# A change to a kernel

A Trainium2 kernel in raw Bass. Each change is traced through the code before it is run; then its result is given, and at the end why.

## The inputs

From the reference program:

~~~python
kernel_name = 'mk_adaln_ffn_d1_seqx_r4_66b874'
~~~

The reference program's inputs, by name, type and shape:

~~~text
x: float32 [4, 512, 512]
cond_2048: float32 [4, 512]
L0_cond_W_emb: float32 [512, 1024]
L0_cond_b_emb: float32 [1024]
L0_cond_g_norm: float32 [512]
L0_cond_W_qkv: float32 [512, 1536]
L0_cond_g_q: float32 [32]
L0_cond_g_k: float32 [32]
L0_cond_W_out: float32 [512, 512]
L0_ffn_ln1_w: float32 [512]
L0_ffn_ln2_w: float32 [512]
L0_ffn_kv_d_w: float32 [512, 128]
L0_ffn_q_d_w: float32 [512, 128]
L0_ffn_k_u_w: float32 [128, 256]
L0_ffn_v_u_w: float32 [128, 512]
L0_ffn_q_u_w: float32 [128, 256]
L0_ffn_rope_k_w: float32 [512, 256]
L0_ffn_rope_q_w: float32 [128, 256]
L0_ffn_o_w: float32 [512, 512]
L0_ffn_sh_gate: float32 [512, 256]
L0_ffn_sh_up: float32 [512, 256]
L0_ffn_sh_down: float32 [256, 512]
L0_ffn_r_gate: float32 [7, 512, 256]
L0_ffn_r_up: float32 [7, 512, 256]
L0_ffn_r_down: float32 [7, 256, 512]
L0_ffn_router_w: float32 [512, 7]
L0_ffn_router_b: float32 [7]
~~~

## The kernel

This version passes the check below. Parts that the changes do not touch are left out, as marked.

~~~python
from contextlib import ExitStack
import math
import numpy as np
import concourse.bass as bass
from concourse import mybir
F32 = mybir.dt.float32
F32R = mybir.dt.float32r
I32 = mybir.dt.int32
ALU = mybir.AluOpType
ACT = mybir.ActivationFunctionType
AX = mybir.AxisListType
P = 128
B, S, D = 4, 512, 512
NT, NC = S // P, D // P
H, DH = 16, 32
# ... lines 16 to 18 left out
NE, NR = 8, 7
NI = INNER // P
# ... lines 21 to 24 left out
NEG = -1e30
MAGIC = 0x5F3759DF
XSTACK = 3 * DH
# ... lines 28 to 31 left out
OW = HALF + VW
STEPS_P = 2 * NT
NB = 2 * B
STEPS_H = H * NT
NSTEPS = NB * STEPS_H
# ... lines 37 to 39 left out
GROUP = 4
NX = 2 * GROUP
def phase(k):
    return 1 if k < B else 2
# ... lines 44 to 56 left out
def beside_heads(k):
    i, j, after, at = k - 1, k + 1, k + 2, {}
# ... lines 59 to 64 left out
    for b in (i, k):
        past = STEPS_H * (k - b)
        for p in range(NPR if b >= 0 else 0):
            if not by_turns(b, p):
                keys = [(11, ("sums", b, p))]
                if p % 2:
                    c = p // 2
                    last = b == NB - 1 and by_turns(b, p + 2)
                    wait = 28 if b == NB - 2 and c == NC - 1 else 24
                    keys += [(14, ("inverse", b, c)), (17, ("inverse_out", b, c)), (19, ("inverse_in", b, c)),
                             (22 if last else wait, ("divide", b, c)),
                             (23 if last else wait + 1 if c else 31, ("o_split", b, c))]
                for m, key in keys:
                    if 0 <= STEPS_P * p + m - past < STEPS_H:
                        put((STEPS_P * p + m - past,), [key])
    if i >= 0:
        put((23, 27, 31, 35) if phase(j) == 1 else ((25, 29, 33, 37) if k == NB - 1 else (22, 24, 28, 31)), each("out", i, NT))
        if phase(i) == 2:
# ... lines 83 to 92 left out
    if j < NB and phase(j) == 1:
# ... lines 94 to 108 left out
    if after < NB:
        square, norm, scale = normalize(after)
        if phase(j) == 1:
# ... lines 112 to 142 left out
def steps_of(engine):
    at = {}
    for k in range(NB):
        for m in range(STEPS_H):
            for key in BESIDE[k].get(m, ()):
                at.setdefault(k * STEPS_H + m + later(engine, key), []).append(key)
    assert max(at) < NSTEPS
    return at
LAG_VALUE, LAG_LO, LAG_W2 = 1, 1, -2
ACT_STEPS, DVE_STEPS = steps_of("ACT"), steps_of("DVE")
AFTER = [("back", LAST, NPR - 1), ("turn_o", LAST, NC - 1)] + [("out", LAST, t) for t in range(NT)]
AFTER += [("square2", LAST, t) for t in range(NT)] + [("x2", LAST, c) for c in range(NC)] + [("router", LAST, n) for n in range(2)]
def head_step(M):
    k, m = divmod(M, STEPS_H)
    p, n = divmod(m, STEPS_P)
    return k, p, n % 2, n // 2
def head_of(p, side):
    return p // 2 * HPG + p % 2 + 2 * side
def slot_of(p, side):
    return p % 4 * 2 + side
def max_turn(M):
    p, m = divmod(M + TURN_AHEAD, STEPS_P)
    return p if m == 0 and 0 < p < NB * NPR else None
def loads_at(m):
    if m % STEPS_P:
        return ()
    q = m // STEPS_P + 3
    return (q // NPR, q % NPR),
def pair_done(M):
    m = M - (STEPS_P - 1) - LAG - 1
    return m // STEPS_P if m >= 0 and m % STEPS_P == 0 else None
IN_ORDER = list(FIRST) + [("max", 0)]
for M_ in range(NSTEPS):
    IN_ORDER += [("max", max_turn(M_))] if max_turn(M_) else []
    IN_ORDER += BESIDE[M_ // STEPS_H].get(M_ % STEPS_H, [])
# ... lines 178 to 186 left out
NROUTED = (2 * B * S - NR) // P + NR
# ... lines 188 to 195 left out
PAY = 3
SMALL_AT, TILES_AT, TILES_SIZE = 1152, 8160, 24576
WEIGHTS_AT, SBUF_END = TILES_AT + TILES_SIZE, 229344
class Ring:
    def __init__(self, name, sem, banks, no=None):
        self.banks, self.n, self.no = banks, len(banks), no
        self.full = [sem(f"{name}_full{i}") for i in range(self.n)]
        self.free = [sem(f"{name}_free{i}") for i in range(self.n)]
    def item(self, m):
        return self.no[m] if self.no else m
    def bank(self, m):
        return self.banks[self.item(m) % self.n]
    def wait_free(self, eng, m):
        m = self.item(m)
        if m >= self.n:
            eng.wait_ge(self.free[m % self.n], m // self.n)
    def wait_full(self, eng, m):
        m = self.item(m)
        eng.wait_ge(self.full[m % self.n], m // self.n + 1)
    def wait_read(self, eng, m):
        m = self.item(m)
        eng.wait_ge(self.free[m % self.n], m // self.n + 1)
    def filled(self, ins, m):
        ins.then_inc(self.full[self.item(m) % self.n], 1)
    def cleared(self, ins, m):
        ins.then_inc(self.free[self.item(m) % self.n], 1)
def build(nc, x_d, cond_d, wemb_d, bemb_d, gnorm_d, wqkv_d, gq_d, gk_d, wout_d, ln1_d, ln2_d, kvd_d,
# ... lines 223 to 226 left out
    acc_s = dram("acc_s", (B * S + SPARE, D))
    acc2_s = dram("acc2_s", (B * S + SPARE, D))
    x2_s = dram("x2_s", (B * S + SPARE, D))
    by_batch = lambda t: t[0:B * S].rearrange("(b t p) n -> b p t n", t=NT, p=P)
    split_s = dram("split_s", (NG, P, 4, S))
    inv_s = dram("inverse_s", (HPG, S))
    with ExitStack() as ctx:
        sem = lambda name: ctx.enter_context(nc.semaphore(name))
        psum = ctx.enter_context(nc.psum_tensor("psum", [P, 8, 512], F32))
        at = lambda name, where, shape, dt=F32: nc.alloc_sbuf_tensor_at(name, shape, dt, offset=where)
        class Strip:
            def __init__(self, where):
                self.where = where
            def __call__(self, name, shape, dt=F32):
                t = at(name, self.where, shape, dt)
                self.where += -(-math.prod(shape[1:]) * 4 // 32) * 32
                return t
        small = Strip(SMALL_AT)
        ident, identr = small("ident", [P, P]), small("identr", [P, P], F32R)
        below = small("below", [P, P])
        causal = small("causal", [P, S])
        vcol = small("vcol", [P, 38])
        logits = small("logits", [P, B * NT, NE])
        mask = small("mask", [P, P], F32R)
        modall = small("modall", [P, B, 2 * NC])
        gqk = small("gqk", [P, 1])
        sst, rst = small("sst", [P, NT]), small("rst", [P, 2, NT])
        sst2, rst2 = small("sst2", [P, NT]), small("rst2", [P, 2, NT])
        rsh = small("rsh", [P, 2, NT * 2 * H])
        nmax, rden = small("nmax", [P, 2, 2 * NT]), small("prob_sums", [P, HPG * NT])
        rwh, rwl = small("rwh", [P, NC, NE], F32R), small("rwl", [P, NC, NE], F32R)
        rb = small("rb", [P, NE])
        row_of = small("row_of_slot", [P, NROUTED], I32)
        w_of = small("weight_of_slot", [P, NROUTED])
        expert_of = small("expert_of_tile", [P, NROUTED], I32)
        assert small.where <= TILES_AT
        heads_ = Strip(TILES_AT)
# ... lines 264 to 281 left out
        kqh, kql = second("kq_hi", [P, 2, S], F32R), second("kq_lo", [P, 2, S], F32R)
# ... lines 283 to 289 left out
        split = rest("split", [P, 4, S], F32R)
        probs = rest("probs", [P, NX, S])
        vals = [rest(f"vals{n}", [P, NT, H, VW]) for n in range(2)]
        vs = rest("vs", [P, 2, S])
        stack = rest("stack", [P, 2, NSTK, S], F32R)
        oh, ol = rest("o_hi", [P, NC, S], F32R), rest("o_lo", [P, NC, S], F32R)
        raw, inv = rest("o_chunk", [P, 2, S]), rest("inverse_sums", [P, S])
        oc = at("o_by_tokens", rest.where - 4 * S, [P, NT, P])
        ev = rest("o_pair", [P, S])
        mrow = rest("max_rows", [P, P], F32R)
        yt = rest("yt", [P, NT, D])
        xh, xl = rest("xh", [P, NC, S], F32R), rest("xl", [P, NC, S], F32R)
        junk = rest("junk", [P, S])
# ... lines 303 to 306 left out
        wemb = at("w_emb", rest.where - 4 * (2 * NT * RD + NT * 2 * H + S + 2 * NC * S), [P, NC, 2 * D])
# ... lines 308 to 325 left out
        best, low = work("best", [P, 2, B * NT]), work("lowest", [P, B * NT])
        wsum, wtop = work("wsum", [P, 2, B * NT]), work("wtop", [P, 2, B * NT])
        count_i, tiles_i = work("count_int", [P, NE], I32), work("tiles_int", [P, NE], I32)
        ends = [work(f"tile_ends{i}", [P, 8 + NE]) for i in range(3)]
        slot = work("slot", [P, 2, B * NT])
        slot_i, part_i = work("slot_int", [P, 2, B * NT], I32), work("part_int", [P, 2, 2, B * NT], I32)
        part = work("part", [P, 2, 2, B * NT])
        ones = work("ones", [P, P])
        upto, tok1 = work("upto", [P, P]), work("token_plus_1", [P, B * NT])
        ef, rf, rtmp = work("expert_f", [P, NROUTED]), work("row_f", [P, NROUTED]), work("row_tmp", [P, NROUTED])
        assert work.where <= last_.where - ew_size * (2 * NR - 1)
        final = Strip(WEIGHTS_AT)
        sum2, sum1 = final("second_sums", [P, B, NT, D]), final("first_sums", [P, B, NT, D])
        v_ld, v2_ld = sem("vectors_loaded"), sem("small_tables_loaded")
        c_ok, r_ok, m_ok = sem("constants_ready"), sem("rounded_constants_ready"), sem("vals_and_stack_set")
        ones_ok = sem("ones_set")
        step = sem("dve_steps")
        vT, wemb_ld, mod_mm = sem("vectors_turned"), sem("w_emb_loaded"), sem("modulation_product")
        rw_ok, rw_hi, rw_lo = (sem(f"router_weights_{x}") for x in ("scaled", "hi", "lo"))
        spare_set = sem("spare_rows_set")
        w1_ld = [sem(f"w1_loaded{c}") for c in range(2)]
        w1_hi, w1_lo = sem("w1_hi_ready"), sem("w1_lo_ready")
        o1_ld, o1_id, o1_hi, o1_lo = (sem(f"wout_{x}") for x in ("loaded", "plus_identity", "hi_ready", "lo_ready"))
        w2_ld, w2_sc, w2_hi, w2_lo = (sem(f"w2_{x}") for x in ("loaded", "scaled", "hi_ready", "lo_ready"))
        o2_ld, o2_hi, o2_lo = (sem(f"wo_{x}") for x in ("loaded", "hi_ready", "lo_ready"))
        x_ld, x_sq, x_n = sem("x_loaded"), sem("x_squares"), sem("x_normalized")
        h_sq, h_n = sem("h_squares"), sem("h_normalized")
        hi_ok = sem("hi_of_psum")
        v_ok, v_hi, v_lo = sem("value_ready"), sem("value_hi"), sem("value_lo")
        qk_ok = sem("qk_copied")
        hsq, hsum = sem("head_squares"), sem("head_square_sums")
        h_sc = sem("heads_scaled")
        rot_in, rot, rot_add = sem("rotary_inputs"), sem("rotary_terms"), sem("rotary_added")
        k_st, q_st = sem("split_k_stored"), sem("split_q_stored")
        stack_ld, rows_ld = [sem(f"stack_loaded{i}") for i in range(4)], [sem(f"max_rows_loaded{i}") for i in range(2)]
        pv_mm = sem("pv_products")
        sums_ld, heads_mv = [sem(f"prob_sums_loaded{i}") for i in range(2)], sem("odd_pair_moved")
        inv_ok, inv_st, inv_ld = sem("sums_inverted"), sem("inverse_sums_stored"), sem("inverse_sums_loaded")
        o_div, o_hi, o_lo = sem("o_divided"), sem("o_hi_ready"), sem("o_lo_ready")
        y1_st = sem("x1_stored")
        r_ld, x1_ld, acc_ok, acc_st, x2_st = sem("second_x_loaded"), sem("residual_loaded"), sem("acc_ready"), sem("acc_stored"), sem("x2_rows_stored")
        lg_ok = sem("logits_ready")
        ring = Ring("ring", sem, (0, 1), RING_NO)
        sq = Ring("scores", sem, (2, 3, 6))
        sk = Ring("scoresT", sem, (4, 5))
        o = Ring("pv", sem, (7,))
        es_ld, es_hi, es_lo = (sem(f"shared_{x}") for x in ("loaded", "hi", "lo"))
        er_ld = [sem(f"expert{e}_loaded") for e in range(NR)]
        er_hi, er_lo, er_lo2 = (sem(f"expert_{x}") for x in ("hi", "lo_by_pool", "lo_by_dve"))
        xg_ld, y_st = ([sem(f"tile_{x}{i}") for i in range(2)] for x in ("rows_loaded", "stored"))
        xg_got, y_added = ([sem(f"tile_{x}{i}") for i in range(2)] for x in ("rows_gathered", "added"))
        t_mm, x_hi, x_lo = (sem(f"tile_{x}") for x in ("turned", "x_hi", "x_lo"))
        g_mm, g_silu, h_v = (sem(f"tile_{x}") for x in ("gate_up", "silu", "h"))
        h_mm, h_hi, h_lo = (sem(f"tile_{x}") for x in ("h_turned", "h_hi", "h_lo"))
        y_mm, y_out = sem("tile_down"), sem("tile_y")
        g_exp, g_step, g_mm_r = sem("router_exp"), sem("router_steps"), sem("router_products")
        routed, out_st = sem("slots_ready"), sem("output_stored")
        experts_known = sem("expert_of_tile_ready")
# ... lines 384 to 401 left out
        CONSTANTS, MEMORY = 9, 4
# ... lines 403 to 412 left out
        def _(sp):
# ... lines 414 to 427 left out
            def load_pair(k, q):
                p = NPR * k + q
                if p >= 4:
                    sk.wait_full(sp, STEPS_P * (p - 4) + STEPS_P - 1)
# ... lines 432 to 464 left out
            def load_inverse(k, c):
# ... lines 466 to 468 left out
                sp.dma_start(inv[:, :], inv_s.unsqueeze(1).broadcast_to([HPG, DH, S])).then_inc(inv_ld, 16)
# ... lines 470 to 509 left out
            for row, src in ((32, gq_d), (33, gk_d)):
                sp.dma_start(vrow[row:row + 1, :].rearrange("a (h d) -> a h d", d=DH),
                             src.rearrange("(a d) -> a d", a=1).unsqueeze(1).broadcast_to([1, HPG, DH])).then_inc(v_ld, 16)
# ... lines 513 to 521 left out
            sp.dma_start(rb[:, 0:NR], rb_d.rearrange("(a e) -> a e", a=1).broadcast_to([P, NR])).then_inc(v2_ld, 16)
            sp.dma_start(o1_raw[:, :, :], wout_d.rearrange("(c p) n -> p c n", p=P)).then_inc(o1_ld, 16)
            sp.wait_ge(c_ok, CONSTANTS)
            for t_ in (acc_s, acc2_s, x2_s):
                sp.dma_start(t_[B * S:, :], oh[:, 0, :].bitcast(F32)).then_inc(spare_set, 16)
# ... lines 527 to 538 left out
            for k in range(NB):
                i, j = k - 1, k + 1
                for m in range(STEPS_H):
                    if max_turn(k * STEPS_H + m) is not None:
                        place_rows(max_turn(k * STEPS_H + m))
# ... lines 544 to 562 left out
                    if i >= 0 and phase(i) == 1 and m == (38 if k == B - 2 else 46):
                        store_x1(i)
                    if i >= 0 and phase(i) == 2 and m == 46:
                        store_acc(i)
                    if i >= 0 and phase(i) == 2 and m == 54:
# ... lines 568 to 578 left out
                    if k == B and m == 54:
                        ring.wait_full(sp, ("out", B - 1, NT - 1))
                        sp.dma_start(o2_raw[:, :, :], ow_d.rearrange("(c p) n -> p c n", p=P)).then_inc(o2_ld, 16)
                        sp.dma_start(ln2row[:, :], ln2_d.rearrange("(a n) -> a n", a=1).broadcast_to([P, D])).then_inc(o2_ld, 16)
# ... lines 583 to 602 left out
            sk.wait_full(sp, NSTEPS - 1)
# ... lines 604 to 645 left out
        def _(pe):
            def three(out, lhs, rhs, ready=None):
                n = len(lhs)
                for i, ((ah, al), (bh, bl)) in enumerate(zip(lhs, rhs)):
# ... lines 650 to 653 left out
                    last = nc.tensor.matmul(out, ah, bl, start=False, stop=(i == n - 1))
                return last
            def turn(key, src):
                ring.wait_free(pe, key)
                for t in range(NT):
                    last = nc.tensor.transpose(psum[:, ring.bank(key), t * P:(t + 1) * P], src(t), ident[:, :])
                ring.filled(last, key)
            def product(key, lhs, rhs, ready=None):
                ring.wait_free(pe, key)
                n = rhs[0][0].shape[-1]
                ring.filled(three(psum[:, ring.bank(key), 0:n], lhs, rhs, ready), key)
# ... lines 665 to 681 left out
            def beside(key):
# ... lines 683 to 696 left out
                elif kind == "qk":
# ... lines 698 to 707 left out
                    else:
                        ring.wait_free(pe, key)
                        three(psum[:, ring.bank(key), 0:256], [latent(0, t)], [w2(W2_KU, 256)])
                        ring.filled(three(psum[:, ring.bank(key), 256:512], tokens(t), w2d(256, 256)), key)
# ... lines 712 to 725 left out
                elif kind == "back":
# ... lines 727 to 729 left out
                    for t in range(NT):
                        last = nc.tensor.transpose(psum[:, ring.bank(key), t * P:t * P + OW],
                                                   (ev if p % 2 else raw[:, p // 2 % 2, :])[0:OW, t * P:(t + 1) * P],
                                                   ident[0:OW, 0:OW])
                    ring.filled(last, key)
# ... lines 735 to 756 left out
                elif kind == "upto":
                    pe.wait_ge(ones_ok, 1)
                    ring.wait_free(pe, key)
                    bank = ring.bank(key)
                    nc.tensor.matmul(psum[:, bank, 0:P], ones[:, :], below[:, :], start=True, stop=True)
                    ring.filled(nc.tensor.matmul(psum[:, bank, P:P + 1], below[:, :], ones[:, 0:1], start=True, stop=True), key)
                elif kind == "router":
                    if at_[0] == 0:
# ... lines 765 to 769 left out
                        last = three(psum[0:NE, ring.bank(key), :], [(rwh[:, c, :], rwl[:, c, :]) for c in range(NC)], chans())
                    else:
                        ring.wait_read(pe, ("router", j, 0))
                        ring.wait_free(pe, key)
                        for t in range(NT):
                            last = nc.tensor.transpose(psum[:, ring.bank(key), t * NE:(t + 1) * NE],
                                                       junk[0:NE, t * P:(t + 1) * P], ident[0:NE, 0:NE])
                    ring.filled(last, key)
            def scores(M):
                k, q, side, t = head_step(M)
                if M % STEPS_P == 0:
                    wait_stack(pe, M // STEPS_P)
                sq.wait_free(pe, M)
                n = (t + 1) * P if phase(k) == 2 else S
                st = stack[0:XSTACK, :, slot_of(q, side)]
                sq.filled(nc.tensor.matmul(psum[:, sq.bank(M), 0:n], st[:, 0, t * P:(t + 1) * P], st[:, 1, 0:n],
                                           start=True, stop=True), M)
            def turn_max(p):
                key = ("max", p)
                ring.wait_free(pe, key)
                for m in (STEPS_P - 2, STEPS_P - 1):
                    sq.wait_read(pe, STEPS_P * p + m)
                ring.filled(nc.tensor.transpose(psum[0:2 * NT, ring.bank(key), 0:P], nmax[:, p % 2, :], ident[:, :]), key)
            def scores_t(M):
                k, q, side, t = head_step(M)
                if M % STEPS_P == 0:
                    p = M // STEPS_P
                    pe.wait_ge(rows_ld[p % 2], 16 * (p // 2 + 1))
                sk.wait_free(pe, M)
                masked = phase(k) == 2
                lo = t * P if masked else 0
                bank = sk.bank(M)
                st = stack[0:XSTACK + 1, :, slot_of(q, side)]
                last = nc.tensor.matmul(psum[:, bank, lo:S], st[:, 1, t * P:(t + 1) * P], st[:, 0, lo:S],
                                        start=True, stop=not masked)
                if masked:
                    last = nc.tensor.matmul(psum[:, bank, lo:lo + P], identr[:, :], mask[:, :], start=False, stop=True)
                sk.filled(last, M)
            def pv(M):
                k, q, side, t = head_step(M)
                p, at_ = M // STEPS_P, side * HALF
                if M % STEPS_P == 0:
                    o.wait_free(pe, p)
                if M % STEPS_H == 0:
                    for n in (NT - 2, NT - 1):
                        ring.wait_read(pe, ("v", k, n))
                sk.wait_read(pe, M)
                lo = t * P if phase(k) == 2 else 0
                nc.tensor.matmul(psum[at_:at_ + VW, o.bank(p), lo:S], vals[k % 2][:, t, head_of(q, side), :], probs[:, M % NX, lo:S],
                                 start=(t == 0), stop=(t == NT - 1)).then_inc(pv_mm, 1)
            pe.wait_ge(c_ok, CONSTANTS)
            pe.wait_ge(v_ld, 6 * 16)
            nc.tensor.transpose(psum[:, 2, 0:34], vrow[0:34, :], ident[0:34, 0:34]).then_inc(vT, 1)
            pe.wait_ge(step, 1)
            pe.wait_ge(wemb_ld, 32)
            for m in range(2 * NC):
                for c in range(NC):
                    last = nc.tensor.matmul(psum[:, 3, m * B:(m + 1) * B], wemb[:, c, m * P:(m + 1) * P],
                                            vcol[:, c:16:4], start=(c == 0), stop=(c == NC - 1))
            last.then_inc(mod_mm, 1)
            for key in FIRST:
                if key in RING_NO:
                    beside(key)
            pe.wait_ge(r_ok, 2)
            pe.wait_ge(m_ok, MEMORY)
            for M in range(LEAD):
                scores(M)
                if M == STEPS_P + 1:
                    turn_max(0)
            for M in range(NSTEPS + LAG):
                if M + LEAD < NSTEPS:
                    scores(M + LEAD)
                if M < NSTEPS:
                    if max_turn(M) is not None:
                        turn_max(max_turn(M))
                    scores_t(M)
                if (M - LAG) % GROUP == GROUP - 1 and M > LAG:
                    for n in range(GROUP):
                        pv(M - LAG - GROUP + 1 + n)
                if M < NSTEPS:
                    for key in BESIDE[M // STEPS_H].get(M % STEPS_H, ()):
                        if key in RING_NO:
                            beside(key)
            def tile_turn(i):
                if i in ROUTED:
                    pe.wait_ge(xg_got[i % 2], 16 * (ROUTED.index(i) // 2 + 1))
                else:
                    pe.wait_ge(xg_ld[i % 2], 16 * (i // 2 + 1))
                if i >= 2:
                    pe.wait_ge(x_lo, i - 1)
                else:
                    sk.wait_read(pe, NSTEPS - 2 + i)
                for c in range(NC):
                    last = nc.tensor.transpose(psum[:, XB[i % 2], c * P:(c + 1) * P], xg[:, i % 2, c * P:(c + 1) * P],
                                               ident[:, :])
                last.then_inc(t_mm, 1)
            expert = {}
            def weight(i, n, c):
                if i not in ROUTED:
                    return (esh, esl)[n][:, c, :]
                return (erh, erl)[n][:, bass.ds(expert[i], 1), c, :].rearrange("p a n -> p (a n)")
            def gate_up(i, half):
                q = i % 2
                if half == 0:
                    if i == 0:
# ... lines 875 to 886 left out
                    else:
                        sq.wait_read(pe, NSTEPS - 2 + i)
                for c in (2 * half, 2 * half + 1):
                    out = psum[:, GB[q], :]
                    nc.tensor.matmul(out, xth[:, q, c, :], weight(i, 0, c), start=(c == 0), stop=False)
                    nc.tensor.matmul(out, xtl[:, q, c, :], weight(i, 0, c), start=False, stop=False)
                    last = nc.tensor.matmul(out, xth[:, q, c, :], weight(i, 1, c), start=False, stop=(c == NC - 1))
                if half == 1:
                    last.then_inc(g_mm, 1)
            def turn_h(i):
                q = i % 2
                pe.wait_ge(h_v, i + 1)
                if i >= 2:
                    pe.wait_ge(h_lo, i - 1)
                elif i == 0:
                    sq.wait_read(pe, NSTEPS - 3)
                for n in range(NI):
                    last = nc.tensor.transpose(psum[:, HB, (q * NI + n) * P:(q * NI + n + 1) * P],
                                               hv[:, q, n * P:(n + 1) * P], ident[:, :])
                last.then_inc(h_mm, 1)
            def down(i):
                q = i % 2
                pe.wait_ge(h_lo, i + 1)
                if i:
                    pe.wait_ge(y_out, i)
                else:
                    o.wait_read(pe, NB * NPR - 1)
                for n in range(NI):
                    out = psum[:, YB, :]
                    nc.tensor.matmul(out, hth[:, q, n, :], weight(i, 0, NC + n), start=(n == 0), stop=False)
                    nc.tensor.matmul(out, htl[:, q, n, :], weight(i, 0, NC + n), start=False, stop=False)
                    last = nc.tensor.matmul(out, hth[:, q, n, :], weight(i, 1, NC + n), start=False, stop=(n == NI - 1))
                last.then_inc(y_mm, 1)
# ... lines 920 to 926 left out
            def table_product(n):
                pe.wait_ge(g_step, step_chunk(n))
                for j in range(NT):
                    last = nc.tensor.matmul(psum[:, 1, 0:PAY * NROUTED], onehot[:, n % 2, j, :],
                                            load[:, n % 2, j].rearrange("p a n -> p (a n)"),
                                            start=(n == 0 and j == 0), stop=(n == CHUNKS - 1 and j == NT - 1))
                last.then_inc(g_mm_r, 1)
# ... lines 934 to 967 left out
        def _(act):
            def copy(out, src):
                return nc.scalar.activation(out, src, ACT.Copy)
            def bank_of(key):
                ring.wait_full(act, key)
                return psum[:, ring.bank(key), :]
            def hi_of(key, out):
                copy(out, bank_of(key)).then_inc(hi_ok, 1)
            def hi_of_value(key, out):
                n = VALUE_NO[key]
                act.wait_ge(v_ok, n + 1)
                copy(out, vs[:, n % 2, :]).then_inc(v_hi, 1)
            def beside(key):
# ... lines 981 to 1013 left out
                elif kind == "qk":
                    n, = at_
                    t, c = divmod(n, 2)
                    if j < B:
                        ring.cleared(copy(qk[:, t, c * D:(c + 1) * D], bank_of(key)), key)
                    else:
                        bank = bank_of(key)
                        copy(qk[:, t, c * D:(c + 1) * D].rearrange("p (h d) -> p h d", d=DH)[:, :, 0:RD],
                             bank[:, 0:H * RD].rearrange("p (h d) -> p h d", d=RD)).then_inc(qk_ok, 1)
# ... lines 1023 to 1025 left out
                        ring.cleared(copy(rp[:, c, :], bank[:, H * RD:]), key)
                elif kind == "v":
                    t, = at_
                    if j >= 2:
                        act.wait_ge(pv_mm, STEPS_H * (j - 1))
                    ring.cleared(copy(vals[j % 2][:, t, :, 0:DH], bank_of(key).rearrange("p (h d) -> p h d", d=DH)), key)
# ... lines 1032 to 1041 left out
                elif kind == "o_split":
# ... lines 1043 to 1048 left out
                    copy(oh[:, c, :], raw[:, c % 2, :]).then_inc(o_hi, 1)
# ... lines 1050 to 1056 left out
            def max_rows(p):
                key = ("max", p)
                ring.cleared(copy(mrow[DH * (p % 2):DH * (p % 2) + 2 * NT, :], bank_of(key)[0:2 * NT, 0:P]), key)
            def pair_out(p):
# ... lines 1061 to 1069 left out
                o.cleared(copy(to[0:OW, :], psum[0:OW, o.bank(p), :]), p)
            def weights(key):
                kind, n = key
                if kind == "wo1":
                    act.wait_ge(o1_id, n + 1)
                    copy(o1h[:, n, :], o1_raw[:, n, :]).then_inc(o1_hi, 1)
                elif kind == "w2":
                    at_, width = W2_CUT[n]
                    if n < NC:
                        act.wait_ge(w2_sc, n + 1)
                    else:
                        act.wait_ge(w2_ld, 7 * 16)
                    copy(w2h[:, at_:at_ + width], w2_raw[:, at_:at_ + width]).then_inc(w2_hi, 1)
                elif kind == "wo2":
                    act.wait_ge(o2_ld, 32)
                    copy(o2h[:, n, :], o2_raw[:, n, :]).then_inc(o2_hi, 1)
                else:
                    act.wait_ge(es_ld, 48)
                    copy(esh[:, n, :], es_raw[:, n, :]).then_inc(es_hi, 1)
            act.wait_ge(vT, 1)
            for t in range(NT):
                beside(FIRST[t])
            act.wait_ge(c_ok, CONSTANTS)
            copy(identr[:, :], ident[:, :]).then_inc(r_ok, 1)
            copy(mask[:, :], vs[:, 0, 0:P]).then_inc(r_ok, 1)
            act.wait_ge(m_ok, MEMORY)
            for c in range(NC):
                act.wait_ge(w1_ld[c // 2], 32)
                copy(w1h[:, c, :], w1_raw[:, c, :]).then_inc(w1_hi, 1)
            for key in FIRST[NT:]:
                beside(key)
                if key == ("turn", 0, 0, "k"):
                    ring.wait_read(act, key)
                    place_first("k")
                    act.wait_ge(v_lo, VALUE_NO["turn", 0, 0, "q"] + 1)
                    place_first("q")
                if key == ("v", 0, 0):
                    act.wait_ge(rw_ok, 1)
                    copy(rwh[:, :, :], rwt[:, :, :]).then_inc(rw_hi, 1)
# ... lines 1109 to 1112 left out
            for M in range(NSTEPS):
                k, m = divmod(M, STEPS_H)
                sk.wait_full(act, M)
                if M >= NX:
                    act.wait_ge(pv_mm, M - NX + 1)
                lo = head_step(M)[3] * P if phase(k) == 2 else 0
                sk.cleared(nc.scalar.activation(probs[:, M % NX, lo:S], psum[:, sk.bank(M), lo:S], ACT.Exp, scale=SCALE), M)
# ... lines 1120 to 1179 left out
                    beside(("x2", LAST, 3))
                for e, c in HI_EARLY.get(s, ()):
                    split_expert(e, c)
                if s < NSHARED:
                    shared_out(s)
                if s == CHOOSE_SLOT - 1:
                    act.wait_ge(lg_ok, B)
                    nc.scalar.activation(tied[:, :, :], logits[:, :, :], ACT.Exp, scale=-1.0).then_inc(g_exp, 1)
                for e, c in HI_LATE.get(s, ()):
                    split_expert(e, c)
        @block.gpsimd
        def _(pool):
            nc.gpsimd.memset(ident[:, :], 0.0).then_inc(c_ok, 1)
            nc.gpsimd.memset(vs[:, :, 0:P], 0.0).then_inc(c_ok, 1)
            nc.gpsimd.memset(causal[:, :], 0.0).then_inc(c_ok, 1)
            nc.gpsimd.memset(below[:, :], 1.0).then_inc(c_ok, 1)
            pool.wait_ge(c_ok, 4)
            nc.gpsimd.affine_select(out=ident[:, :], in_=ident[:, :], compare_op=ALU.not_equal, fill=1.0, base=0,
                                    pattern=[[-1, P]], channel_multiplier=1).then_inc(c_ok, 1)
            nc.gpsimd.affine_select(out=vs[:, 0, 0:P], in_=vs[:, 0, 0:P], compare_op=ALU.is_ge, fill=NEG, base=0,
                                    pattern=[[1, P]], channel_multiplier=-1).then_inc(c_ok, 1)
            nc.gpsimd.affine_select(out=causal[:, S - P:], in_=causal[:, S - P:], compare_op=ALU.is_ge, fill=NEG, base=0,
                                    pattern=[[-1, P]], channel_multiplier=1).then_inc(c_ok, 1)
            nc.gpsimd.affine_select(out=below[:, :], in_=below[:, :], compare_op=ALU.is_ge, fill=0.0, base=-1,
                                    pattern=[[1, P]], channel_multiplier=-1).then_inc(c_ok, 1)
            nc.gpsimd.memset(oh[:, 0, :].bitcast(F32), 0.0).then_inc(c_ok, 1)
            pool.wait_ge(c_ok, CONSTANTS)
            def lo_of_value(key, hi, out):
                n = VALUE_NO[key]
                pool.wait_ge(v_hi, n + 1)
                nc.gpsimd.tensor_tensor(out, vs[:, n % 2, :], hi.bitcast(F32), ALU.subtract).then_inc(v_lo, 1)
            def beside(key):
                kind, j, *at_ = key
# ... lines 1213 to 1217 left out
                elif kind == "qk" and j < B:
# ... lines 1219 to 1227 left out
                    nc.gpsimd.tensor_tensor(vs[:, n % 2, :], src, src, ALU.mult).then_inc(hsq, 1)
                elif kind == "rope":
# ... lines 1230 to 1233 left out
                    r = lambda a: vs[:, n % 2, a * 256:(a + 1) * 256].rearrange("p (h d) -> p h d", d=RD)
# ... lines 1235 to 1270 left out
            for n in range(NC):
                d = o1_raw[:, n, n * P:(n + 1) * P]
                nc.gpsimd.tensor_tensor(d, d, ident[:, :], ALU.add).then_inc(o1_id, 1)
            for k in range(NB):
                for m in range(STEPS_H):
# ... lines 1276 to 1326 left out
        def _(dve):
# ... lines 1328 to 1337 left out
            def over_tokens(a, n):
                return a.unsqueeze(1).broadcast_to([P, B * NT, n])
            def over_last(a, n):
                return a.unsqueeze(2).broadcast_to([P, B * NT, n])
# ... lines 1342 to 1350 left out
            def lo_of(key, hi, out):
                dve.wait_ge(hi_ok, HI_NO[key] + 1)
                ring.cleared(V.tensor_tensor(out, psum[:, ring.bank(key), :], hi.bitcast(F32), ALU.subtract), key)
            def value(key, s1, s2):
# ... lines 1355 to 1358 left out
                src = psum[:, ring.bank(key), :]
                if s2 is None:
                    V.tensor_scalar(vs[:, n % 2, :], src, s1, None, ALU.mult).then_inc(v_ok, 1)
                else:
                    V.tensor_scalar(vs[:, n % 2, :], src, s1, s2, ALU.mult, ALU.add).then_inc(v_ok, 1)
                dve.wait_ge(v_ok, n + 1)
                dve.sem_inc(ring.free[RING_NO[key] % 2], 1)
            def beside(key):
# ... lines 1367 to 1387 left out
                elif kind == "hsum":
# ... lines 1389 to 1392 left out
                    V.tensor_reduce(ssh[:, t, c * H:(c + 1) * H], vs[:, n % 2, :].rearrange("p (h d) -> p h d", d=DH),
# ... lines 1394 to 1399 left out
                elif kind == "hscale":
# ... lines 1401 to 1404 left out
                    V.tensor_tensor(x, x, r.unsqueeze(3).broadcast_to([P, NT, HPG, DH]), ALU.mult).then_inc(h_sc, 1)
                elif kind == "rope":
# ... lines 1407 to 1415 left out
                    t1 = vs[:, n % 2, 0:256].rearrange("p (h d) -> p h d", d=RD)
                    t2 = vs[:, n % 2, 256:512].rearrange("p (h d) -> p h d", d=RD)
                    wide = lambda a, w: a.unsqueeze(1).broadcast_to([P, H, w])
# ... lines 1419 to 1442 left out
                elif kind == "back":
                    p, = at_
                    ring.wait_full(dve, key)
                    src = psum[:, ring.bank(key), :].rearrange("p (t a d) -> p t a d", a=2, d=HALF)
# ... lines 1447 to 1449 left out
                    ring.cleared(V.tensor_tensor(to, src[:, :, :, 0:DH], r.unsqueeze(3).broadcast_to([P, NT, 2, DH]),
                                                 ALU.mult), key)
                elif kind == "out":
                    t, = at_
                    ring.wait_full(dve, key)
                    if j < B:
                        if t == 0:
                            dve.wait_ge(y1_st, 16 * j)
                        ring.cleared(V.tensor_copy(yt[:, t, :], psum[:, ring.bank(key), :]), key)
                    else:
                        if t == 0:
                            dve.wait_ge(x1_ld, 16 * (j - B + 1))
                        ring.cleared(V.tensor_tensor(res[:, t, :], psum[:, ring.bank(key), :], res[:, t, :], ALU.add), key)
# ... lines 1463 to 1475 left out
                elif kind == "upto":
                    ring.wait_full(dve, key)
                    bank = ring.bank(key)
                    glink(V.tensor_copy(upto[:, :], psum[:, bank, 0:P]))
                    glink(V.tensor_scalar(tok1[:, :], upto[:, 0:B * NT], float(P), 1.0, ALU.mult, ALU.add))
                    glink(V.tensor_scalar(spare1[:, :], psum[:, bank, P:P + 1], float(B * S + 1), None, ALU.add))
                    glink(V.tensor_tensor(tok1[:, :], tok1[:, :], psum[:, bank, P:P + 1].broadcast_to([P, B * NT]), ALU.add))
                    dve.sem_inc(ring.free[RING_NO[key] % 2], 1)
                    glink(V.tensor_copy(payload[:, :, :, 0], tok1[:, :].unsqueeze(1).broadcast_to([P, 2, B * NT])))
# ... lines 1485 to 1490 left out
                elif kind == "router":
                    ring.wait_full(dve, key)
                    if at_[0] == 0:
                        ring.cleared(V.tensor_copy(junk[0:NE, :], psum[0:NE, ring.bank(key), :]), key)
                    else:
                        V.tensor_tensor(logits[:, (j - B) * NT:(j - B + 1) * NT, :],
                                        psum[:, ring.bank(key), 0:NT * NE].rearrange("p (t e) -> p t e", e=NE),
                                        rb[:, :].unsqueeze(1).broadcast_to([P, NT, NE]), ALU.add).then_inc(lg_ok, 1)
                        dve.wait_ge(lg_ok, j - B + 1)
                        dve.sem_inc(ring.free[RING_NO[key] % 2], 1)
            def maximum(M):
                k, q, side, t = head_step(M)
                sq.wait_full(dve, M)
                c = side * NT + t
                out = nmax[:, M // STEPS_P % 2, c:c + 1]
                if phase(k) == 1:
                    sq.cleared(V.tensor_reduce(out, psum[:, sq.bank(M), :], AX.X, ALU.max, negate=True), M)
                else:
                    x = psum[:, sq.bank(M), 0:(t + 1) * P]
                    sq.cleared(V.tensor_tensor_reduce(out=x, in0=x, in1=causal[:, (NT - 1 - t) * P:], scale=-1.0, scalar=-NEG,
                                                      op0=ALU.add, op1=ALU.min, accum_out=out), M)
            for n in range(2):
                V.memset(vals[n][:, :, :, :], 1.0).then_inc(m_ok, 1)
            V.memset(stack[XSTACK:XSTACK + 1, 1, :, :].bitcast(F32), 1.0).then_inc(m_ok, 1)
            V.memset(psum[DH:HALF, o.banks[0], :], 0.0).then_inc(m_ok, 1)
            dve.wait_ge(vT, 1)
            link(V.tensor_copy(vcol[:, 0:34], psum[:, 2, 0:34]))
            link(V.tensor_tensor(gqk[:, :], vcol[:, 32:33], vcol[:, 33:34], ALU.mult))
            link(V.memset(rwt[:, :, NR:NE], 0.0))
            link(V.memset(rb[:, NR:NE], 0.0))
            for key in FIRST[NT:3 * NT]:
                beside(key)
            for c in range(NC):
                dve.wait_ge(w1_hi, c + 1)
                V.tensor_tensor(w1l[:, c, :], w1_raw[:, c, :], w1h[:, c, :].bitcast(F32), ALU.subtract).then_inc(w1_lo, 1)
            dve.wait_ge(mod_mm, 1)
            link(V.tensor_tensor(modall[:, :, :], psum[:, 3, 0:2 * NC * B].rearrange("p (m b) -> p b m", b=B),
                                 vcol[:, 16:16 + 2 * NC].unsqueeze(1).broadcast_to([P, B, 2 * NC]), ALU.add))
            link(V.scalar_tensor_tensor(out=modall[:, :, 0:NC], in0=modall[:, :, 0:NC], scalar=1.0,
                                        in1=vcol[:, 24:24 + NC].unsqueeze(1).broadcast_to([P, B, NC]),
                                        op0=ALU.add, op1=ALU.mult))
            dve.wait_ge(r_ok, 2)
            for key in FIRST[3 * NT:]:
                beside(key)
                if key == ("hnorm", 0, 3):
                    dve.wait_ge(v2_ld, 64)
                    dve.sem_inc(rw_ok, 1)
                if key == ("turn", 0, 0, "k"):
                    dve.wait_ge(rw_hi, 1)
                    V.tensor_tensor(rwl[:, :, :], rwt[:, :, :], rwh[:, :, :].bitcast(F32), ALU.subtract).then_inc(rw_lo, 1)
            for M in range(LEAD):
                maximum(M)
            for M in range(NSTEPS):
                if M + LEAD < NSTEPS:
                    maximum(M + LEAD)
                if M < NSTEPS:
                    k, m = divmod(M, STEPS_H)
                    for key in DVE_STEPS.get(M, ()):
                        if key[0] == "w2":
                            n = key[1]
                            if n < NC:
                                dve.wait_ge(w2_ld, 7 * 16)
                                w = w2_raw[:, n * 512:(n + 1) * 512]
                                V.tensor_scalar(w, w, vcol[:, 28 + n:29 + n], None, ALU.mult).then_inc(w2_sc, 1)
                        elif key[0] not in ("wo1", "wo2", "ws"):
                            beside(key)
                    if k == LAST and m == 1:
                        ring.wait_full(dve, ("v", LAST, NT - 1))
                        V.memset(ones[:, :], 1.0).then_inc(ones_ok, 1)
            def lo_of_x(i):
                dve.wait_ge(x_hi, i + 1)
                V.tensor_tensor(xtl[:, i % 2].rearrange("p c t -> p (c t)"), psum[:, XB[i % 2], :],
                                xth[:, i % 2].rearrange("p c t -> p (c t)").bitcast(F32), ALU.subtract).then_inc(x_lo, 1)
            def hidden(i):
                q = i % 2
                dve.wait_ge(g_silu, i + 1)
                if i >= 2:
                    dve.wait_ge(h_mm, i - 1)
                V.tensor_tensor(hv[:, q, :], psum[:, GB[q], INNER:], sg[:, q, :], ALU.mult).then_inc(h_v, 1)
            def lo_of_h(i):
                q = i % 2
                dve.wait_ge(h_hi, i + 1)
                V.tensor_tensor(htl[:, q].rearrange("p n t -> p (n t)"), psum[:, HB, q * INNER:(q + 1) * INNER],
# ... lines 1574 to 1608 left out
            def weigh_and_place():
                glink(V.tensor_tensor(wsum[:, 0, :], best[:, 0, :], best[:, 1, :], ALU.add))
                glink(V.reciprocal(wsum[:, 1, :], wsum[:, 0, :]))
                glink(V.scalar_tensor_tensor(out=wtop[:, :, :], in0=best[:, :, :], scalar=1.0 / SCALING,
                                            in1=wsum[:, 1, :].unsqueeze(1).broadcast_to([P, 2, B * NT]),
# ... lines 1614 to 1628 left out
            def find_slots():
                both = top[:, :, :, 0:NR]
                glink(V.tensor_tensor(both, both, slot_e[:, :, 0:NR].unsqueeze(1).broadcast_to([P, 2, B * NT, NR]), ALU.mult))
# ... lines 1632 to 1639 left out
            def chunk_tiles(n):
# ... lines 1641 to 1644 left out
                glink(V.tensor_tensor(hit[:, :, :], upto_p[:, 0:NROUTED].unsqueeze(1).broadcast_to([P, NT, NROUTED]),
                                      part[:, 0, k, j].unsqueeze(2).broadcast_to([P, NT, NROUTED]), ALU.is_equal))
                glink(V.tensor_tensor(load[:, n % 2, :, :, :], hit[:, :, :].unsqueeze(2).broadcast_to([P, NT, PAY, NROUTED]),
                                      payload[:, k, j, :].unsqueeze(3).broadcast_to([P, NT, PAY, NROUTED]), ALU.mult))
            def chunk_rows(n):
                k, j = chunk_of(n)
                glink(V.tensor_tensor(onehot[:, n % 2, :, :], upto_p.unsqueeze(1).broadcast_to([P, NT, P]),
                                      part[:, 1, k, j].unsqueeze(2).broadcast_to([P, NT, P]), ALU.is_equal))
# ... lines 1653 to 1663 left out
            def find_experts():
                glink(V.tensor_tensor(passed[:, :, :], upto_p[:, 0:NROUTED].unsqueeze(2).broadcast_to([P, NROUTED, NR - 1]),
                                      ends[1][:, 8:8 + NR - 1].unsqueeze(1).broadcast_to([P, NROUTED, NR - 1]), ALU.is_ge))
# ... lines 1667 to 1753 left out
def rope_tables():
    half = RD // 2
    freq = (1.0 / np.float32(10000.0) ** (np.arange(0, RD, 2, dtype=np.float32) / np.float32(RD))).astype(np.float32)
    ang = np.outer(np.arange(S, dtype=np.float32), freq).astype(np.float32)
    cos, sin = np.cos(ang), np.sin(ang)
    return (np.concatenate([cos, cos], 1).astype(np.float32), np.concatenate([-sin, sin], 1).astype(np.float32))
def kernel(**inputs):
# ... lines 1761 to 1774 left out
    args.append(nc.dram_tensor("out_dram", (B, S, D), F32, kind="ExternalOutput").ap())
# ... lines 1776 to 1778 left out
~~~

## The check

Each version is built for the chip and then run in the instruction-level simulator with its race detector on. The run must end, and the outputs must be finite and agree with the reference within bounds. A version can fail by a data race, a semaphore race, a deadlock, NaN or inf, wrong values, a read of memory that it has not written, or a refusal by the build. The simulator fills memory that was never written with NaN and refuses most reads of bytes that still belong to an earlier tile.

## Change 1, to the kernel above

~~~diff
--- before.py
+++ after.py
@@ -158,6 +158,8 @@
     return k, p, n % 2, n // 2
 def head_of(p, side):
     return p // 2 * HPG + p % 2 + 2 * side
+def pair_of(M):
+    return (M - B * STEPS_H) // 2
 def slot_of(p, side):
     return p % 4 * 2 + side
 def max_turn(M):
@@ -242,12 +244,12 @@
                 self.where += -(-math.prod(shape[1:]) * 4 // 32) * 32
                 return t
         small = Strip(SMALL_AT)
-        ident, identr = small("ident", [P, P]), small("identr", [P, P], F32R)
+        ident = small("ident", [P, P])
         below = small("below", [P, P])
         causal = small("causal", [P, S])
         vcol = small("vcol", [P, 38])
         logits = small("logits", [P, B * NT, NE])
-        mask = small("mask", [P, P], F32R)
+        keep = small("keep", [P, P])
         modall = small("modall", [P, B, 2 * NC])
         gqk = small("gqk", [P, 1])
         sst, rst = small("sst", [P, NT]), small("rst", [P, 2, NT])
@@ -337,7 +339,8 @@
         final = Strip(WEIGHTS_AT)
         sum2, sum1 = final("second_sums", [P, B, NT, D]), final("first_sums", [P, B, NT, D])
         v_ld, v2_ld = sem("vectors_loaded"), sem("small_tables_loaded")
-        c_ok, r_ok, m_ok = sem("constants_ready"), sem("rounded_constants_ready"), sem("vals_and_stack_set")
+        c_ok, m_ok = sem("constants_ready"), sem("vals_and_stack_set")
+        kept = sem("exponentials_masked")
         ones_ok = sem("ones_set")
         step = sem("dve_steps")
         vT, wemb_ld, mod_mm = sem("vectors_turned"), sem("w_emb_loaded"), sem("modulation_product")
@@ -796,15 +799,10 @@
                     p = M // STEPS_P
                     pe.wait_ge(rows_ld[p % 2], 16 * (p // 2 + 1))
                 sk.wait_free(pe, M)
-                masked = phase(k) == 2
-                lo = t * P if masked else 0
-                bank = sk.bank(M)
+                lo = t * P if phase(k) == 2 else 0
                 st = stack[0:XSTACK + 1, :, slot_of(q, side)]
-                last = nc.tensor.matmul(psum[:, bank, lo:S], st[:, 1, t * P:(t + 1) * P], st[:, 0, lo:S],
-                                        start=True, stop=not masked)
-                if masked:
-                    last = nc.tensor.matmul(psum[:, bank, lo:lo + P], identr[:, :], mask[:, :], start=False, stop=True)
-                sk.filled(last, M)
+                sk.filled(nc.tensor.matmul(psum[:, sk.bank(M), lo:S], st[:, 1, t * P:(t + 1) * P], st[:, 0, lo:S],
+                                           start=True, stop=True), M)
             def pv(M):
                 k, q, side, t = head_step(M)
                 p, at_ = M // STEPS_P, side * HALF
@@ -813,7 +811,10 @@
                 if M % STEPS_H == 0:
                     for n in (NT - 2, NT - 1):
                         ring.wait_read(pe, ("v", k, n))
-                sk.wait_read(pe, M)
+                if phase(k) == 2:
+                    pe.wait_ge(kept, pair_of(M) + 1)
+                else:
+                    sk.wait_read(pe, M)
                 lo = t * P if phase(k) == 2 else 0
                 nc.tensor.matmul(psum[at_:at_ + VW, o.bank(p), lo:S], vals[k % 2][:, t, head_of(q, side), :], probs[:, M % NX, lo:S],
                                  start=(t == 0), stop=(t == NT - 1)).then_inc(pv_mm, 1)
@@ -830,7 +831,6 @@
             for key in FIRST:
                 if key in RING_NO:
                     beside(key)
-            pe.wait_ge(r_ok, 2)
             pe.wait_ge(m_ok, MEMORY)
             for M in range(LEAD):
                 scores(M)
@@ -1090,8 +1090,6 @@
             for t in range(NT):
                 beside(FIRST[t])
             act.wait_ge(c_ok, CONSTANTS)
-            copy(identr[:, :], ident[:, :]).then_inc(r_ok, 1)
-            copy(mask[:, :], vs[:, 0, 0:P]).then_inc(r_ok, 1)
             act.wait_ge(m_ok, MEMORY)
             for c in range(NC):
                 act.wait_ge(w1_ld[c // 2], 32)
@@ -1190,13 +1188,13 @@
         @block.gpsimd
         def _(pool):
             nc.gpsimd.memset(ident[:, :], 0.0).then_inc(c_ok, 1)
-            nc.gpsimd.memset(vs[:, :, 0:P], 0.0).then_inc(c_ok, 1)
+            nc.gpsimd.memset(keep[:, :], -NEG).then_inc(c_ok, 1)
             nc.gpsimd.memset(causal[:, :], 0.0).then_inc(c_ok, 1)
             nc.gpsimd.memset(below[:, :], 1.0).then_inc(c_ok, 1)
             pool.wait_ge(c_ok, 4)
             nc.gpsimd.affine_select(out=ident[:, :], in_=ident[:, :], compare_op=ALU.not_equal, fill=1.0, base=0,
                                     pattern=[[-1, P]], channel_multiplier=1).then_inc(c_ok, 1)
-            nc.gpsimd.affine_select(out=vs[:, 0, 0:P], in_=vs[:, 0, 0:P], compare_op=ALU.is_ge, fill=NEG, base=0,
+            nc.gpsimd.affine_select(out=keep[:, :], in_=keep[:, :], compare_op=ALU.is_ge, fill=0.0, base=0,
                                     pattern=[[1, P]], channel_multiplier=-1).then_inc(c_ok, 1)
             nc.gpsimd.affine_select(out=causal[:, S - P:], in_=causal[:, S - P:], compare_op=ALU.is_ge, fill=NEG, base=0,
                                     pattern=[[-1, P]], channel_multiplier=1).then_inc(c_ok, 1)
@@ -1509,6 +1507,12 @@
                     x = psum[:, sq.bank(M), 0:(t + 1) * P]
                     sq.cleared(V.tensor_tensor_reduce(out=x, in0=x, in1=causal[:, (NT - 1 - t) * P:], scale=-1.0, scalar=-NEG,
                                                       op0=ALU.add, op1=ALU.min, accum_out=out), M)
+            def keep_causal(M):
+                t, at_ = head_step(M)[3], (M - 1) % NX
+                for m in (M - 1, M):
+                    sk.wait_read(dve, m)
+                x = probs[:, at_:at_ + 2, t * P:(t + 1) * P]
+                V.tensor_tensor(x, x, keep[:, :].unsqueeze(1).broadcast_to([P, 2, P]), ALU.min).then_inc(kept, 1)
             for n in range(2):
                 V.memset(vals[n][:, :, :, :], 1.0).then_inc(m_ok, 1)
             V.memset(stack[XSTACK:XSTACK + 1, 1, :, :].bitcast(F32), 1.0).then_inc(m_ok, 1)
@@ -1529,7 +1533,7 @@
             link(V.scalar_tensor_tensor(out=modall[:, :, 0:NC], in0=modall[:, :, 0:NC], scalar=1.0,
                                         in1=vcol[:, 24:24 + NC].unsqueeze(1).broadcast_to([P, B, NC]),
                                         op0=ALU.add, op1=ALU.mult))
-            dve.wait_ge(r_ok, 2)
+            dve.wait_ge(c_ok, CONSTANTS)
             for key in FIRST[3 * NT:]:
                 beside(key)
                 if key == ("hnorm", 0, 3):
@@ -1543,6 +1547,8 @@
             for M in range(NSTEPS):
                 if M + LEAD < NSTEPS:
                     maximum(M + LEAD)
+                if M > B * STEPS_H and M % 2 == 0:
+                    keep_causal(M - 1)
                 if M < NSTEPS:
                     k, m = divmod(M, STEPS_H)
                     for key in DVE_STEPS.get(M, ()):
@@ -1557,6 +1563,7 @@
                     if k == LAST and m == 1:
                         ring.wait_full(dve, ("v", LAST, NT - 1))
                         V.memset(ones[:, :], 1.0).then_inc(ones_ok, 1)
+            keep_causal(NSTEPS - 1)
             def lo_of_x(i):
                 dve.wait_ge(x_hi, i + 1)
                 V.tensor_tensor(xtl[:, i % 2].rearrange("p c t -> p (c t)"), psum[:, XB[i % 2], :],
~~~

### Trace

1. The diff in order.
- `pair_of(M)` is new and does arithmetic only.
- `identr` leaves the `small` strip; `mask` (F32R) becomes `keep` (F32, same size).
- Semaphore `r_ok` goes; `kept` comes.
- `scores_t` drops its second matmul into `sk` banks 4 and 5.
- `pv` in phase 2 waits on `kept` instead of `sk.wait_read`.
- PE loses `wait_ge(r_ok, 2)`; ACT loses the two rounding copies.
- Pool fills `keep` instead of `vs[:, :, 0:P]`.
- DVE gains `keep_causal`, which rewrites `probs` in place; its `r_ok` wait becomes `c_ok`.
- DVE calls it on even M above 256, and once after the loop.

2. Constants: NT=4, so STEPS_P=8, STEPS_H=16*4=64, NB=8, NSTEPS=512, NX=8. Phase 2 starts at M=B*STEPS_H=256.

3. Do the two entries of a pair share one t? `head_step` gives side n%2 and t n//2. M=256,257 give t=0 with sides 0,1; M=262,263 give t=3; M=510,511 give n=6,7 and t=3. `at_ = (M-1) % NX` is 0 for M=257, 4 for 261 and 6 for 511, so `at_:at_+2` stays within 8 slots. Both slots need the same diagonal block, and the slice names exactly it.

4. Counting `kept`. The loop calls at M=258 with 257, at 260 with 259, up to M=510 with 509. The call after the loop takes 511. That is 128 increments. `pair_of(256)=pair_of(257)=0`, so `pv` waits for 1; `pair_of(400)=72` waits for 73; `pair_of(511)=127` waits for 128. No pair is skipped or doubled, and only DVE increments the semaphore.

5. Does `keep_causal` read finished exponentials? It waits `sk.wait_read(dve, m)` for both m. For 256 that is free[0] >= 129, for 257 free[1] >= 129. `sk.cleared` is attached to the exp activation itself, and only those increment these semaphores, in step order. The new waiter consumes nothing, so a different increment cannot satisfy it. The written slice lies inside `lo:S` with lo=t*P, so every byte read came from the exp.

6. Can ACT overwrite a slot while DVE is masking it? Exp(M) waits `pv_mm >= M-7`, meaning pv(M-8) has completed. That pv waited for `kept` of its pair, whose increment rides on the DVE instruction. Exp(264) therefore follows pv(256), which follows mask pair 0. The read by PE is ordered too: exp to DVE through free, DVE to PE through `kept`. Losing the direct `sk.wait_read` in `pv` leaves no gap.

7. Does the new DVE wait close a cycle? At DVE step M (even), `maximum(M+LEAD)` is issued first, then exp(M-1) is awaited. Exp(M-1) needs pv(M-9), whose group ends at M-7 or M-9. PE issues it at step M-7+LAG at the latest. The mask for that group was issued by DVE step M-6, already past. PE needs score banks freed by maxima up to M-7+LAG+LEAD-3, which are past for LAG up to 10. It needs `sk` banks freed by exps up to M-9+LAG, independent of this DVE wait while LAG is at most 7. The value of LAG is left out; the exp/pv cycle of slots (exp(M) needing a group ending up to M-5) already bounds it to 6.

8. The other direction: PE at step M' runs pv up to M'-LAG. It needs DVE at step M'-LAG+1, before that step's side work. DVE then needs scores up to M'-LAG+1+LEAD; PE has issued M'+LEAD, which suffices for LAG of at least 1. DVE's earlier side work needs PE side work up to M'-LAG, also issued. ACT reaches exp(M-1) after its side work through M-2, while DVE has finished its steps through M-1; the printed one-step lags fit that. The body of `later` is left out and cannot be checked. At the tail, pv(511) at M'=511+LAG needs the call after DVE's loop; all scores and PE side work of the loop are already issued then. `keep_causal(511)` waits on exp(511), not on pv(511). No cycle appears.

9. Who fills `keep` before use? Pool's memset writes 1e30, `pool.wait_ge(c_ok, 4)` orders the select after it, and the total remains 4+4+1=9=CONSTANTS. DVE waits for `c_ok` 9 before its main loop, covering `keep` and `causal`.

10. Are values preserved? The select keeps 1e30 where column-partition >= 0, else 0. In `scores_t`, partitions are keys and columns queries, so kept entries have query at or after key, as the old mask had. `min(exp,1e30)` is the exp and `min(exp,0)` is 0. Could an unmasked future score overflow the exp, given a maximum over causal entries only? q and k are normalized per head and scaled, so differences are of modest size; even inf would be replaced by 0 under min before pv.

11. Removing the matmul changes the accumulation flags: the first is now start=True, stop=True, a single write to `lo:S`. The PSUM page of the Trainium skill says the first matmul overwrites its outputs, so nothing depended on the second one.

12. Removed `r_ok` waits. PE keeps `c_ok` 9 for `ident` and `m_ok` for the memsets. Bank 2 was guarded by `step`, still present; bank 3's read by `modall` never hung on `r_ok`. DVE's wait had protected the mask staged in `vs[:, 0, 0:P]`; Pool no longer stages it there, so `value` has no mask to overwrite. `value` fills all 512 columns of its slot, so the zero fill is not needed by it. Left-out readers cannot be judged.

13. Legality and space. The DVE operation has two SBUF inputs starting at partition 0, FP32, with matching shapes [128,2,128]. The VectorE page warns about inputs in different quadrants; these share one. `keep` repeats with step 0 as an input only. The strip shrinks by 512 bytes, and semaphores stay equal in number.

14. Weighing: no printed line yields a fault. The riskiest new access is the in-place write to `probs` by DVE between exp and pv; `pe.wait_ge(kept, pair_of(M) + 1)` together with exp's `pv_mm` wait closes it. The remaining doubt lies in the unseen lag schedule. The forecast is a pass.

Verdict before the run: it passes the check (chance of passing: 87 in 100).

### Result

The version produced NaN or inf.

~~~text
NonfiniteError: dt.float32@psum_set+2048:[[4096, 128], [1, 512]]_acted has 317 nonfinite elements, 0.48370361328125%
~~~

## Trying a fix

The activation of 512 fp32 columns on 128 partitions at PSUM offset 2048 gave 317 nonfinite elements, 0.4837 per cent. At 512 elements a bank that is bank 4, so an even M of `sk`; in phase 2, 512 columns mean `lo` = 0, t = 0. `maximum` leaves future keys out, so a future score can exceed its query's maximum without bound. The removed `mask` matmul sank such scores before `ACT.Exp`; now exp overflows, and the check stops there, before `keep_causal`'s min. Step 10 wrongly trusted that min. A repair must bound the exponent before exp. Clamping on ACT adds no wait between engines. Since `mrow` is rounded to F32R, kept scores can pass zero slightly; 8 in `causal` lowers them all, and division by the sums cancels that.

~~~diff
--- before.py
+++ after.py
@@ -341,5 +341,5 @@
         v_ld, v2_ld = sem("vectors_loaded"), sem("small_tables_loaded")
         c_ok, m_ok = sem("constants_ready"), sem("vals_and_stack_set")
-        kept = sem("exponentials_masked")
+        kept, floored = sem("exponentials_masked"), sem("exponents_bounded")
         ones_ok = sem("ones_set")
         step = sem("dve_steps")
@@ -1115,5 +1115,10 @@
                     act.wait_ge(pv_mm, M - NX + 1)
                 lo = head_step(M)[3] * P if phase(k) == 2 else 0
-                sk.cleared(nc.scalar.activation(probs[:, M % NX, lo:S], psum[:, sk.bank(M), lo:S], ACT.Exp, scale=SCALE), M)
+                x, scale = psum[:, sk.bank(M), lo:S], SCALE
+                if phase(k) == 2:
+                    nc.scalar.activation(x, x, ACT.Relu, scale=-1.0).then_inc(floored, 1)
+                    act.wait_ge(floored, M - B * STEPS_H + 1)
+                    scale = -SCALE
+                sk.cleared(nc.scalar.activation(probs[:, M % NX, lo:S], x, ACT.Exp, scale=scale), M)
                 if pair_done(M) is not None:
                     pair_out(pair_done(M))
@@ -1190,5 +1195,5 @@
             nc.gpsimd.memset(ident[:, :], 0.0).then_inc(c_ok, 1)
             nc.gpsimd.memset(keep[:, :], -NEG).then_inc(c_ok, 1)
-            nc.gpsimd.memset(causal[:, :], 0.0).then_inc(c_ok, 1)
+            nc.gpsimd.memset(causal[:, :], 8.0).then_inc(c_ok, 1)
             nc.gpsimd.memset(below[:, :], 1.0).then_inc(c_ok, 1)
             pool.wait_ge(c_ok, 4)
~~~

Relu of the negated scores is at least zero, so Exp with `-SCALE` gives at most 1, and `keep_causal` still zeroes the future entries. `floored` counts to 256 and is raised and awaited by ACT alone, so no new cycle arises; it costs one more semaphore. The remaining risks are an F32R error above 8, which is unlikely, and a fault later in phase 2, such as a deadlock through the left-out lags, that the overflow hid. Chance of passing: 83 in 100.

The patched version passed the check.

The run confirms that bounding the exponent ahead of `ACT.Exp` cures the overflow; the patched version was not run on a chip. The masking by `keep_causal` stays. The price is a second ACT instruction over `lo:S` with a wait on `floored` in each of the 256 phase 2 steps, and one more semaphore. The 8.0 in `causal` was not tested alone, and its route through `place_rows` rests on left-out lines.

## Why change 1 failed

The deciding rule is the simulator's own, seen in the message: an activation whose result is not finite ends the run, whatever a later instruction makes of it. Before the change, the second matmul had added NEG to the future entries, so their exponentials came out as 0.

On a chip the kept entries are finite and min should turn inf into 0, so likely only the checker objects; this was not run.

The trace in hindsight. Step 10 is wrong on the overflow. It asked the right question and closed it with "q and k are normalized per head and scaled, so differences are of modest size". The printed lines support that for phase 1 only: Pool's squares stand under `elif kind == "qk" and j < B`, while for `j >= B` ACT copies the bank in another layout and fills `rp`. Lines in both places are left out, so this reading covers the printed part alone. `keep_causal` serves phase 2.

Its second half, "even inf would be replaced by 0 under min before pv", is likely sound for the final values, but the activation that makes the inf is checked first.

Step 14 then ranked the in-place write as the riskiest access and left out the exp's input. Step 11's close, "so nothing depended on the second one", holds for the accumulation flags only: the exp depended on the NEG that the second matmul added. The counts in steps 3, 4, 5 and 13 hold on recount, and so does the ordering in step 6. The patched version keeps that ordering and passes.

To carry over. When a causal mask moves from before the exp to after it while the row maximum still covers only causal entries, show a bound on the future scores for that very phase, or clamp them, and test the intermediate as well as the output against the non-finite rule.
